# Placement of the second half's normalise, block finish, keys and values within the vector engine's MLP tap sequence, now derived from the tap order

A Trainium2 kernel in raw Bass, reviewed for correctness before it was run.

## The reference

~~~python
import numpy as np
import jax
import jax.numpy as jnp
def _softmax(x, axis=-1):
    return jax.nn.softmax(x, axis=axis)
def _gelu(x):
    return jax.nn.gelu(x, approximate=True)
def _silu(x):
    return jax.nn.silu(x)
def _sigmoid(x):
    return jax.nn.sigmoid(x)
def _layernorm(x, axis=-1, eps=1e-05):
    m = jnp.mean(x, axis=axis, keepdims=True)
    v = jnp.var(x, axis=axis, keepdims=True)
    return (x - m) / jnp.sqrt(v + eps)
def _scatter_add(tgt, idx, src, axis=0):
    return tgt.at[idx].add(src)
def _segment_sum(src, seg, n):
    return jax.ops.segment_sum(src, seg, n)
kernel_name = 'mk_conv_seq_d2_conv_nchw128_r4_f4dc82'
def setup_inputs(seed: int=0):
    np.random.seed(seed)
    _w = jnp.asarray
    def _rec_inputs():
        import jax
        import jax.numpy as jnp
        _gk = jax.random.key(seed)
        x = -0.0003929 + 0.9999 * jax.random.normal(jax.random.fold_in(_gk, 1), (32, 32, 16, 16), jnp.float32)
        return x
    x = _rec_inputs()
    def _L0_conv_setup():
        import jax, jax.numpy as jnp
        import numpy as np
        from jax import lax
        DIM = 32
        HEADS = 4
        MLP_RATIO = 4
        EPS = 1e-05
        def _conv(x, w, b, groups=1, pad=0):
            y = lax.conv_general_dilated(x, w, window_strides=(1, 1), padding=[(pad, pad), (pad, pad)], feature_group_count=groups, dimension_numbers=('NCHW', 'OIHW', 'NCHW'))
            return y + b[None, :, None, None]
        def _avg_pool_3s2p1(x):
            s = lax.reduce_window(x, 0.0, lax.add, (1, 1, 3, 3), (1, 1, 2, 2), [(0, 0), (0, 0), (1, 1), (1, 1)])
            return s / 9.0
        def _max_pool_2s2(x):
            return lax.reduce_window(x, -jnp.inf, lax.max, (1, 1, 2, 2), (1, 1, 2, 2), [(0, 0), (0, 0), (0, 0), (0, 0)])
        def _biasfree_ln(x, w):
            mu = jnp.mean(x, axis=1, keepdims=True)
            var = jnp.mean((x - mu) ** 2, axis=1, keepdims=True)
            return x / jnp.sqrt(var + EPS) * w[None, :, None, None]
        def _gelu(x):
            return jax.nn.gelu(x, approximate=False)
        def _elgca_attn(x, dw_w, dw_b, qkvl_w, qkvl_b):
            B, C, H, W = x.shape
            C2, C4 = (C // 2, C // 4)
            x1, x2 = (x[:, :C2], x[:, C2:])
            x1 = _gelu(_conv(x1, dw_w, dw_b, groups=C2, pad=1))
            x2 = _gelu(_conv(x2, qkvl_w, qkvl_b))
            x2 = x2.reshape(B, HEADS, C4, H, W)
            q = jnp.sum(x2[:, :HEADS - 3], axis=1)
            k = x2[:, HEADS - 3]
            v = x2[:, HEADS - 2].reshape(B, C4, H * W)
            lfeat = x2[:, HEADS - 1]
            qf = _avg_pool_3s2p1(q).reshape(B, C4, -1)
            kf = _max_pool_2s2(k).reshape(B, C4, -1)
            qk = jnp.einsum('bcn,bdn->bcd', qf, kf)
            attn = jnp.swapaxes(jax.nn.softmax(qk, axis=1), 1, 2)
            out = jnp.einsum('bcd,bdn->bcn', attn, v).reshape(B, C4, H, W)
            return jnp.concatenate([x1, lfeat, out], axis=1)
        def _elgca_mlp(x, fc1_w, fc1_b, pos_w, pos_b, fc2_w, fc2_b):
            h = _gelu(_conv(x, fc1_w, fc1_b))
            h = h + _gelu(_conv(h, pos_w, pos_b, groups=h.shape[1], pad=1))
            return _conv(h, fc2_w, fc2_b)
        key = jax.random.key(seed)
        ks = jax.random.split(key, 10)
        C = DIM
        C2, C4, CH = (C // 2, C // 4, C * MLP_RATIO)
        s = 0.05
        return {'x': jax.random.normal(ks[0], (32, C, 16, 16), dtype=jnp.float32), 'ln1_w': jnp.ones((C,), jnp.float32), 'ln2_w': jnp.ones((C,), jnp.float32), 'dw_w': jax.random.normal(ks[1], (C2, 1, 3, 3), jnp.float32) * s, 'dw_b': jnp.zeros((C2,), jnp.float32), 'qkvl_w': jax.random.normal(ks[2], (C4 * HEADS, C2, 1, 1), jnp.float32) * s, 'qkvl_b': jnp.zeros((C4 * HEADS,), jnp.float32), 'fc1_w': jax.random.normal(ks[3], (CH, C, 1, 1), jnp.float32) * s, 'fc1_b': jnp.zeros((CH,), jnp.float32), 'pos_w': jax.random.normal(ks[4], (CH, 1, 3, 3), jnp.float32) * s, 'pos_b': jnp.zeros((CH,), jnp.float32), 'fc2_w': jax.random.normal(ks[5], (C, CH, 1, 1), jnp.float32) * s, 'fc2_b': jnp.zeros((C,), jnp.float32)}
    _L0_conv_all = _L0_conv_setup()
    _L0_conv_in = {k: v for k, v in _L0_conv_all.items() if k in ('ln1_w', 'ln2_w', 'dw_w', 'dw_b', 'qkvl_w', 'qkvl_b', 'fc1_w', 'fc1_b', 'pos_w', 'pos_b', 'fc2_w', 'fc2_b')}
    del _L0_conv_all
    def _L1_conv_setup():
        import jax, jax.numpy as jnp
        import numpy as np
        B, C, H, W = (4, 32, 16, 16)
        key = jax.random.key(seed)
        ks = jax.random.split(key, 4)
        X = jax.random.normal(ks[0], (B, C, H, W), dtype=jnp.float32)
        Wq = jax.random.normal(ks[1], (C, C), dtype=jnp.float32) * 0.05
        Wk = jax.random.normal(ks[2], (C, C), dtype=jnp.float32) * 0.05
        Wv = jax.random.normal(ks[3], (C, C), dtype=jnp.float32) * 0.05
        bq = jnp.zeros((C,), dtype=jnp.float32)
        bk = jnp.zeros((C,), dtype=jnp.float32)
        bv = jnp.zeros((C,), dtype=jnp.float32)
        return {'X': X, 'Wq': Wq, 'bq': bq, 'Wk': Wk, 'bk': bk, 'Wv': Wv, 'bv': bv}
    _L1_conv_all = _L1_conv_setup()
    _L1_conv_in = {k: v for k, v in _L1_conv_all.items() if k in ('Wq', 'bq', 'Wk', 'bk', 'Wv', 'bv')}
    del _L1_conv_all
    return {'x': x, 'L0_conv_ln1_w': _L0_conv_in['ln1_w'], 'L0_conv_ln2_w': _L0_conv_in['ln2_w'], 'L0_conv_dw_w': _L0_conv_in['dw_w'], 'L0_conv_dw_b': _L0_conv_in['dw_b'], 'L0_conv_qkvl_w': _L0_conv_in['qkvl_w'], 'L0_conv_qkvl_b': _L0_conv_in['qkvl_b'], 'L0_conv_fc1_w': _L0_conv_in['fc1_w'], 'L0_conv_fc1_b': _L0_conv_in['fc1_b'], 'L0_conv_pos_w': _L0_conv_in['pos_w'], 'L0_conv_pos_b': _L0_conv_in['pos_b'], 'L0_conv_fc2_w': _L0_conv_in['fc2_w'], 'L0_conv_fc2_b': _L0_conv_in['fc2_b'], 'L1_conv_Wq': _L1_conv_in['Wq'], 'L1_conv_bq': _L1_conv_in['bq'], 'L1_conv_Wk': _L1_conv_in['Wk'], 'L1_conv_bk': _L1_conv_in['bk'], 'L1_conv_Wv': _L1_conv_in['Wv'], 'L1_conv_bv': _L1_conv_in['bv']}
def reference(x, L0_conv_ln1_w, L0_conv_ln2_w, L0_conv_dw_w, L0_conv_dw_b, L0_conv_qkvl_w, L0_conv_qkvl_b, L0_conv_fc1_w, L0_conv_fc1_b, L0_conv_pos_w, L0_conv_pos_b, L0_conv_fc2_w, L0_conv_fc2_b, L1_conv_Wq, L1_conv_bq, L1_conv_Wk, L1_conv_bk, L1_conv_Wv, L1_conv_bv):
    import jax
    import jax.numpy as jnp
    def _L0_conv_ref(x, ln1_w, ln2_w, dw_w, dw_b, qkvl_w, qkvl_b, fc1_w, fc1_b, pos_w, pos_b, fc2_w, fc2_b):
        import jax, jax.numpy as jnp
        import numpy as np
        from jax import lax
        DIM = 32
        HEADS = 4
        MLP_RATIO = 4
        EPS = 1e-05
        def _conv(x, w, b, groups=1, pad=0):
            y = lax.conv_general_dilated(x, w, window_strides=(1, 1), padding=[(pad, pad), (pad, pad)], feature_group_count=groups, dimension_numbers=('NCHW', 'OIHW', 'NCHW'))
            return y + b[None, :, None, None]
        def _avg_pool_3s2p1(x):
            s = lax.reduce_window(x, 0.0, lax.add, (1, 1, 3, 3), (1, 1, 2, 2), [(0, 0), (0, 0), (1, 1), (1, 1)])
            return s / 9.0
        def _max_pool_2s2(x):
            return lax.reduce_window(x, -jnp.inf, lax.max, (1, 1, 2, 2), (1, 1, 2, 2), [(0, 0), (0, 0), (0, 0), (0, 0)])
        def _biasfree_ln(x, w):
            mu = jnp.mean(x, axis=1, keepdims=True)
            var = jnp.mean((x - mu) ** 2, axis=1, keepdims=True)
            return x / jnp.sqrt(var + EPS) * w[None, :, None, None]
        def _gelu(x):
            return jax.nn.gelu(x, approximate=False)
        def _elgca_attn(x, dw_w, dw_b, qkvl_w, qkvl_b):
            B, C, H, W = x.shape
            C2, C4 = (C // 2, C // 4)
            x1, x2 = (x[:, :C2], x[:, C2:])
            x1 = _gelu(_conv(x1, dw_w, dw_b, groups=C2, pad=1))
            x2 = _gelu(_conv(x2, qkvl_w, qkvl_b))
            x2 = x2.reshape(B, HEADS, C4, H, W)
            q = jnp.sum(x2[:, :HEADS - 3], axis=1)
            k = x2[:, HEADS - 3]
            v = x2[:, HEADS - 2].reshape(B, C4, H * W)
            lfeat = x2[:, HEADS - 1]
            qf = _avg_pool_3s2p1(q).reshape(B, C4, -1)
            kf = _max_pool_2s2(k).reshape(B, C4, -1)
            qk = jnp.einsum('bcn,bdn->bcd', qf, kf)
            attn = jnp.swapaxes(jax.nn.softmax(qk, axis=1), 1, 2)
            out = jnp.einsum('bcd,bdn->bcn', attn, v).reshape(B, C4, H, W)
            return jnp.concatenate([x1, lfeat, out], axis=1)
        def _elgca_mlp(x, fc1_w, fc1_b, pos_w, pos_b, fc2_w, fc2_b):
            h = _gelu(_conv(x, fc1_w, fc1_b))
            h = h + _gelu(_conv(h, pos_w, pos_b, groups=h.shape[1], pad=1))
            return _conv(h, fc2_w, fc2_b)
        h = _biasfree_ln(x, ln1_w)
        h = _elgca_attn(h, dw_w, dw_b, qkvl_w, qkvl_b)
        out = h + x
        m = _biasfree_ln(out, ln2_w)
        m = _elgca_mlp(m, fc1_w, fc1_b, pos_w, pos_b, fc2_w, fc2_b)
        return out + m
    def _L1_conv_ref(X, Wq, bq, Wk, bk, Wv, bv):
        import jax, jax.numpy as jnp
        import numpy as np
        B, C, H, W = (4, 32, 16, 16)
        b, c, h, w = X.shape
        hw = h * w
        def proj(Wm, bias):
            y = jnp.einsum('bchw,oc->bohw', X, Wm) + bias[None, :, None, None]
            return y.reshape(b, c, hw).transpose(0, 2, 1)
        q = proj(Wq, bq)
        k = proj(Wk, bk)
        v = proj(Wv, bv)
        scores = jnp.einsum('bic,bjc->bij', q, k)
        a = jax.nn.softmax(scores, axis=1)
        x = jnp.einsum('bij,bjc->bic', a, v)
        x = x.transpose(0, 2, 1).reshape(b, c, h, w)
        return X + x
    def _gn(v, G=32, eps=1e-05):
        B_, C_, H_, W_ = v.shape
        g = v.reshape(B_, G, C_ // G, H_, W_)
        m = jnp.mean(g, axis=(2, 3, 4), keepdims=True)
        s = jnp.var(g, axis=(2, 3, 4), keepdims=True)
        return ((g - m) / jnp.sqrt(s + eps)).reshape(v.shape)
    def _ln_c(v, eps=1e-06):
        m = jnp.mean(v, axis=1, keepdims=True)
        s = jnp.var(v, axis=1, keepdims=True)
        return (v - m) / jnp.sqrt(s + eps)
    def _ln_t(v, eps=1e-05):
        m = jnp.mean(v, axis=-1, keepdims=True)
        s = jnp.var(v, axis=-1, keepdims=True)
        return (v - m) / jnp.sqrt(s + eps)
    def _to_tokens(v):
        B_, C_, H_, W_ = v.shape
        return v.reshape(B_, C_, H_ * W_).transpose(0, 2, 1)
    def _from_tokens(t, like):
        B_, C_, H_, W_ = like.shape
        return t.transpose(0, 2, 1).reshape(B_, C_, H_, W_)
    x = _L0_conv_ref(x, L0_conv_ln1_w, L0_conv_ln2_w, L0_conv_dw_w, L0_conv_dw_b, L0_conv_qkvl_w, L0_conv_qkvl_b, L0_conv_fc1_w, L0_conv_fc1_b, L0_conv_pos_w, L0_conv_pos_b, L0_conv_fc2_w, L0_conv_fc2_b)
    x = _L1_conv_ref(x, L1_conv_Wq, L1_conv_bq, L1_conv_Wk, L1_conv_bk, L1_conv_Wv, L1_conv_bv)
    return x
_drawn_inputs = setup_inputs
def setup_inputs(seed=0):
    import zlib
    import numpy as np
    out = dict(_drawn_inputs(seed))
    spreads = {'L0_conv_ln1_w': (1.0, 0.6),
     'L0_conv_ln2_w': (1.0, 0.6),
     'L0_conv_dw_b': (0.0, 0.1),
     'L0_conv_qkvl_b': (0.0, 0.407),
     'L0_conv_fc1_b': (0.0, 0.1),
     'L0_conv_pos_b': (0.0, 0.1),
     'L0_conv_fc2_b': (0.0, 0.1),
     'L1_conv_bq': (0.0, 0.8),
     'L1_conv_bk': (0.0, 0.427),
     'L1_conv_bv': (0.0, 0.1)}
    factors = {'L0_conv_pos_w': 8.0}
    for name, (base, spread) in spreads.items():
        noise = np.random.default_rng([zlib.crc32(name.encode()), seed]).standard_normal(out[name].shape)
        drawn = base * np.exp(spread * noise) if base else spread * noise
        out[name] = jnp.asarray(drawn.astype(out[name].dtype))
    for name, factor in factors.items():
        out[name] = (out[name] * factor).astype(out[name].dtype)
    return out
~~~

## The kernel before

This version passed the check below.

~~~python
from contextlib import ExitStack
import concourse.bass as bass
from concourse import mybir
ALU = mybir.AluOpType
ACT = mybir.ActivationFunctionType
F32 = mybir.dt.float32
AX_X = mybir.AxisListType.X
P = 128
C = 32
G = P // C
B = 32
SIDE = 16
NPIX = SIDE * SIDE
HALVES = 2
BH = B // G // HALVES
COLS = BH * NPIX
BANK = 512
NB = COLS // BANK
C2, C4 = C // 2, C // 4
HID = 128
ROW = SIDE + 1
PROWS = (SIDE + 2) * BH + 1
PADDED = PROWS * ROW
INNER = BH * ROW + 1
ROWS = SIDE * BH
PAIRS = BH // 2
CLASSES = 4
POOLED = NPIX // 4
UNITS = BH * G
TILES = HALVES * G
BATCH_ORDER = [0, 2, 1, 3]
LN_EPS = 1e-5
TAPS = [(dy, dx) for dy in (-1, 0, 1) for dx in (-1, 0, 1)]
CENTRE = 4
ATTN_TAP_ORDER = [4, 0, 1, 2, 3, 5, 6, 7, 8]
ATTN_PE_TAPS = 4
ATTN_DVE_TAPS = len(ATTN_TAP_ORDER) - ATTN_PE_TAPS
ATTN_STEPS = NB * ATTN_PE_TAPS
MLP_PE_TAPS = [3, 3, 3, 3, 3, 3, 3, 4]
def mlp_tap_order():
    order, tail = [], []
    for i in range(TILES):
        own = [(i, tap) for tap in range(MLP_PE_TAPS[i], 9)]
        lead = own[:len(own) // 2]
        for j in range(max(len(tail), len(lead))):
            order += tail[j:j + 1] + lead[j:j + 1]
        tail = own[len(own) // 2:]
    return order + tail
TAP_ORDER = mlp_tap_order()
DVE_AT = {"m1": 4, "X0": 31, "keys0": 33, "values0": 35}
TAPS_AFTER_UNIT = [0, 0, 1, 1, 1, 1, 1, 1, 1, 1, 1, 1, 0, 0, 0, 0]
CONV7_AT = (3, 6)
EXP_PARTS = [range(0, 3), range(3, 9), range(9, UNITS)]
AV_LAG = 9
TAPS_DONE = {at: n + 1 for n, at in enumerate(TAP_ORDER)}
def columns(sizes):
    at, out = 0, {}
    for name, n in sizes:
        out[name] = (at, at + n)
        at += n
    return out, at
FIRST_COLS, FIRST_N = columns([("centre", P), ("ident", P), ("mean", P), ("ln1_w", 1), ("ln2_w", 1)])
SECOND_COLS, SECOND_N = columns([
    ("attn_w", 9), ("attn_b", 1), ("qk_w", 2 * G * C4),
    ("qk_brow", 2 * G * C4), ("ones", P), ("pool", CLASSES * P), ("keep", P), ("is_v", 1),
    ("attn_taps", ATTN_PE_TAPS * P),
])
THIRD_COLS, THIRD_N = columns([
    ("fc1_w", G * HID), ("fc1_b", 1), ("mlp_taps", P * 9), ("pos_w", 9), ("pos_b", 1),
    ("fc2_w", C), ("fc2_b", 1), ("wq", P), ("wk", P), ("wv", P), ("bq", 1), ("bk", 1), ("bv", P),
    ("minus_own", G),
])
def build(nc, x_in, first_in, second_in, third_in, out):
    with ExitStack() as ctx:
        def sb(name, shape):
            return ctx.enter_context(nc.sbuf_tensor(name, shape, F32))
        def sem(name):
            return ctx.enter_context(nc.semaphore(name))
        def half_sems(name):
            return [sem(f"{name}{H}") for H in range(HALVES)]
        ps = ctx.enter_context(nc.psum_tensor("ps", [P, 8, BANK], F32))
        x = sb("x", [P, HALVES, COLS])
        first = sb("first", [P, FIRST_N])
        second = sb("second", [P, SECOND_N])
        third = sb("third", [P, THIRD_N])
        padded = sb("padded", [P, HALVES * (1 + G), PADDED])
        acc = sb("acc", [P, TILES, COLS])
        eps_col = sb("eps_col", [P, 1])
        qk_tok = sb("qk_tok", [P, HALVES, PAIRS * CLASSES * 2 * G * C4])
        kf = sb("kf", [P, HALVES, PAIRS, P])
        qf = sb("qf", [P, HALVES, PAIRS, G * C4])
        att = sb("att", [P, HALVES, BH, C4])
        att_max = sb("att_max", [P, HALVES, BH])
        att_sum = sb("att_sum", [P, HALVES, BH])
        att_inv = sb("att_inv", [P, HALVES, BH])
        att_blocks = sb("att_blocks", [P, HALVES, BH, P])
        mix_w = sb("mix_w", [P, HALVES, BH, P])
        res1 = sb("res1", [P, HALVES, COLS])
        skip = sb("skip", [P, HALVES, COLS])
        m = sb("m", [P, HALVES, COLS])
        X = sb("X", [P, HALVES, COLS])
        v_tok = sb("v_tok", [P, HALVES * BH, 2, G, C])
        prob = sb("prob", [P, 2, G, 2, NPIX])
        k_bias = sb("k_bias", [P, G])
        smin = sb("smin", [P, HALVES * UNITS, 2])
        psum_row = sb("psum_row", [P, HALVES * BH, 2, G])
        inv_row = sb("inv_row", [P, HALVES * BH, 2, G])
        y_out = sb("y_out", [P, HALVES * BH, NPIX])
        def attn_acc(H):
            return acc[:, G * H, :]
        def squares(H):
            return acc[:, G * H + 1, :]
        def rstd(H):
            return acc[:, G * H + 2, :]
        def norm_parity(H):
            return acc[:, G * H + 3, :].rearrange("p (k n) -> p k n", k=CLASSES)
        def k_split(H):
            lo = HALVES + G * H
            return padded[:, lo:lo + G, :].rearrange("p n c -> p (n c)")[:, 0:G * COLS].rearrange(
                "p (g c) -> p g c", g=G)
        def c1(name):
            return first[:, FIRST_COLS[name][0]:FIRST_COLS[name][1]]
        def c2(name):
            return second[:, SECOND_COLS[name][0]:SECOND_COLS[name][1]]
        def c3(name):
            return third[:, THIRD_COLS[name][0]:THIRD_COLS[name][1]]
        def big(H):
            return ps[:, 4 * H:4 * H + NB, :]
        def conv_banks(H):
            return ps[:, 4 * H + NB:4 * H + 2 * NB, :]
        def small(H, which):
            return ps[:, 4 * H + NB + which, :]
        def flat(banks):
            return banks.rearrange("p n c -> p (n c)")
        def tap_view(buf, tap, bank=None):
            dy, dx = TAPS[tap]
            off = INNER + dy * BH * ROW + dx
            n = ROWS if bank is None else ROWS // NB
            off += 0 if bank is None else bank * n * ROW
            return padded[:, buf, off:off + n * ROW].rearrange("p (r s) -> p r s", s=ROW)[:, :, 0:SIDE]
        def rows(ap):
            return ap.rearrange("p (r s) -> p r s", s=SIDE)
        def by_batch(ap):
            return ap.rearrange("p (y b s) -> p b y s", b=BH, s=SIDE)
        def score_bank(H, u):
            return u % 3 if H == 0 else (4, 5, 6, 0, 1, 2)[u % 6]
        SCORES_AHEAD = (3, 6)
        def av_bank(H, b):
            return 3 if H == 0 else (7, 3)[b % 2]
        x_loaded = half_sems("x_loaded")
        first_loaded, second_loaded, third_loaded = sem("first_loaded"), sem("second_loaded"), sem("third_loaded")
        eps_set, attn_border_zeroed, kf_zeroed, blocks_zeroed, mlp_border_zeroed = (
            sem("eps_set"), sem("attn_border_zeroed"), sem("kf_zeroed"), sem("blocks_zeroed"),
            sem("mlp_border_zeroed"))
        centred, squared, var_ready, log_ready, rstd_ready, normed = (
            half_sems("centred"), half_sems("squared"), half_sems("var_ready"), half_sems("log_ready"),
            half_sems("rstd_ready"), half_sems("normed"))
        parity_split, qk_proj, qk_gelu, k_pooled, q_pooled, q_scaled = (
            half_sems("parity_split"), half_sems("qk_proj"), half_sems("qk_gelu"), half_sems("k_pooled"),
            half_sems("q_pooled"), half_sems("q_scaled"))
        att_scores, att_exp_in, att_exp, att_placed, att_turned, mix_ready = (
            half_sems("att_scores"), half_sems("att_exp_in"), half_sems("att_exp"), half_sems("att_placed"),
            half_sems("att_turned"), half_sems("mix_ready"))
        attn_conv_pe, attn_gelu, mixed, res1_ready = (
            half_sems("attn_conv_pe"), half_sems("attn_gelu"), half_sems("mixed"), half_sems("res1_ready"))
        attn_sum, skip_ready = half_sems("attn_sum"), half_sems("skip_ready")
        fc1_done, hid_gelu, conv_pe, conv_sum, conv_gelu = (
            sem("fc1_done"), sem("hid_gelu"), sem("conv_pe"), sem("conv_sum"), sem("conv_gelu"))
        fc2_done, X_ready = half_sems("fc2_done"), half_sems("X_ready")
        q_proj, q_ready, k_proj, k_low_ready, k_ready, v_proj, v_ready = (
            half_sems("q_proj"), half_sems("q_ready"), half_sems("k_proj"), half_sems("k_low_ready"),
            half_sems("k_ready"), half_sems("v_proj"), half_sems("v_ready"))
        k_bias_ready = sem("k_bias_ready")
        scores_done, min_ready, exp_done, v_scaled, av_done, y_ready, stored = (
            sem("scores_done"), sem("min_ready"), sem("exp_done"), sem("v_scaled"), sem("av_done"),
            sem("y_ready"), sem("stored"))
        dve_chain = sem("dve_chain")
        block = ctx.enter_context(nc.Block())
        @block.sync
        def _(sp):
            for H in range(HALVES):
                sp.dma_start(x[:, H, :], x_in[:, H * COLS:(H + 1) * COLS]).then_inc(x_loaded[H], 16)
            sp.dma_start(second[:, :], second_in).then_inc(second_loaded, 16)
            sp.dma_start(third[:, :], third_in).then_inc(third_loaded, 16)
            for beta in range(HALVES * BH):
                sp.wait_ge(y_ready, beta + 1)
                sp.dma_start(out[:, beta * NPIX:(beta + 1) * NPIX], y_out[:, beta, :]).then_inc(stored, 16)
            sp.wait_ge(stored, 16 * HALVES * BH)
        @block.gpsimd
        def _(pool):
            def zero_border(lo, hi, zeroed):
                tiles = padded[:, lo:hi, :]
                last_rows = (PROWS - 1 - BH) * ROW
                pool.memset(tiles[:, :, 0:BH * ROW], 0.0).then_inc(zeroed, 1)
                pool.memset(tiles[:, :, last_rows:PADDED], 0.0).then_inc(zeroed, 1)
                pool.memset(tiles[:, :, BH * ROW:last_rows].rearrange("p n (r s) -> p n r s", s=ROW)[:, :, :, 0:1],
                            0.0).then_inc(zeroed, 1)
            pool.memset(eps_col[:, :], LN_EPS).then_inc(eps_set, 1)
            zero_border(0, HALVES, attn_border_zeroed)
            pool.memset(kf[:, :, :, :], 0.0).then_inc(kf_zeroed, 1)
            pool.memset(att_blocks[:, :, :, :], 0.0).then_inc(blocks_zeroed, 1)
            zero_border(HALVES, HALVES + TILES, mlp_border_zeroed)
            pool.wait_ge(third_loaded, 16)
            for H in range(HALVES):
                pool.wait_ge(res1_ready[H], 1)
                pool.tensor_scalar(skip[:, H, :].rearrange("p (b y s) -> p b y s", b=BH, s=SIDE),
                                   by_batch(res1[:, H, :]), c3("fc2_b"), None, ALU.add).then_inc(skip_ready[H], 1)
        @block.tensor
        def _(pe):
            def centre(ln, H, src):
                for n in range(NB):
                    last = pe.matmul(big(H)[:, n, :], c1("centre"), src[:, H, n * BANK:(n + 1) * BANK],
                                     start=True, stop=True)
                last.then_inc(centred[H], 1)
            def variance(ln, H):
                pe.wait_ge(squared[H], ln + 1)
                for n in range(NB):
                    last = pe.matmul(big(H)[:, n, :], c1("mean"), squares(H)[:, n * BANK:(n + 1) * BANK],
                                     start=True, stop=True)
                last.then_inc(var_ready[H], 1)
            def qk(H):
                pe.wait_ge(parity_split[H], 1)
                pe.matmul(small(H, 0), c2("ones")[0:1, :],
                          c2("qk_brow")[0:1, :].unsqueeze(1).to_broadcast([1, PAIRS * CLASSES, 2 * G * C4]),
                          start=True, stop=False)
                for pair in range(PAIRS):
                    for cl in range(CLASSES):
                        at = (pair * CLASSES + cl) * 2 * G * C4
                        last = pe.matmul(small(H, 0)[:, at:at + 2 * G * C4],
                                         norm_parity(H)[:, cl, pair * P:(pair + 1) * P],
                                         c2("qk_w"), start=False, stop=(pair, cl) == (PAIRS - 1, CLASSES - 1))
                last.then_inc(qk_proj[H], 1)
            def attn_conv(H, first_step, last_step):
                pe.wait_ge(normed[H], 1)
                for step in range(first_step, last_step):
                    n, i = step // ATTN_PE_TAPS, step % ATTN_PE_TAPS
                    last = pe.matmul(big(H)[:, n, :], c2("attn_taps")[:, i * P:(i + 1) * P],
                                     tap_view(H, ATTN_TAP_ORDER[i], n), start=i == 0, stop=i == ATTN_PE_TAPS - 1)
                if last_step == ATTN_STEPS:
                    last.then_inc(attn_conv_pe[H], 1)
            def pool_queries(H):
                pe.wait_ge(qk_gelu[H], 1)
                q_cols = qk_tok[:, H, :].rearrange("p (a k w d) -> p a k w d", a=PAIRS, k=CLASSES, w=2)
                for cl in range(CLASSES):
                    last = pe.matmul(small(H, 1)[:, 64:64 + PAIRS * G * C4], c2("pool")[:, cl * P:(cl + 1) * P],
                                     q_cols[:, :, cl, 0, :], start=cl == 0, stop=cl == CLASSES - 1)
                last.then_inc(q_pooled[H], 1)
            def channel_scores(H):
                pe.wait_ge(k_pooled[H], 1)
                pe.wait_ge(q_scaled[H], 1)
                for b in BATCH_ORDER:
                    pair, half = b // 2, b % 2
                    lo = POOLED * half
                    last = pe.matmul(small(H, half)[:, 128 + pair * G * C4:128 + (pair + 1) * G * C4],
                                     kf[lo:lo + POOLED, H, pair, :], qf[lo:lo + POOLED, H, pair, :],
                                     start=True, stop=True)
                last.then_inc(att_scores[H], 1)
            def turn(H):
                pe.wait_ge(att_placed[H], 1)
                for b in range(BH):
                    last = pe.transpose(small(H, 0)[:, b * P:(b + 1) * P], att_blocks[:, H, b, :], c1("ident"))
                last.then_inc(att_turned[H], 1)
            def mix(H):
                pe.wait_ge(mix_ready[H], 1)
                pe.wait_ge(attn_gelu[H], 1)
                for s, b in enumerate(BATCH_ORDER):
                    at = b * NPIX
                    last = pe.matmul(big(H)[:, at // BANK, at % BANK:at % BANK + NPIX], mix_w[:, H, s, :],
                                     by_batch(attn_acc(H))[:, b, :, :], start=True, stop=True)
                last.then_inc(mixed[H], 1)
            def centre2(H):
                pe.wait_ge(res1_ready[H], 1)
                centre(1, H, res1)
            def fc1(i):
                H, g = i // G, i % G
                if g == 0:
                    pe.wait_ge(normed[H], 2)
                else:
                    pe.wait_ge(hid_gelu, i)
                w = c3("fc1_w")[:, g * HID:(g + 1) * HID]
                for n in range(NB):
                    last = pe.matmul(big(H)[:, n, :], w, m[:, H, n * BANK:(n + 1) * BANK], start=True, stop=True)
                last.then_inc(fc1_done, 1)
            def conv(i, banks=range(NB)):
                H, g = i // G, i % G
                pe.wait_ge(hid_gelu, i + 1)
                if g >= 1:
                    pe.wait_ge(conv_sum, TAPS_DONE[i - 1, MLP_PE_TAPS[i - 1]])
                for n in banks:
                    for tap in range(MLP_PE_TAPS[i]):
                        last = pe.matmul(conv_banks(H)[:, n, :], c3("mlp_taps")[:, tap * P:(tap + 1) * P],
                                         tap_view(HALVES + i, tap, n), start=tap == 0,
                                         stop=tap == MLP_PE_TAPS[i] - 1)
                if banks[-1] == NB - 1:
                    last.then_inc(conv_pe, 1)
            def fc2(H):
                pe.wait_ge(conv_gelu, G * (H + 1))
                for n in range(NB):
                    for part in range(2):
                        for g in range(G):
                            i = G * H + g
                            h = padded[:, HALVES + i, INNER:INNER + ROWS * ROW].rearrange(
                                "p (y b s) -> p b y s", b=BH, s=ROW)[:, :, :, 0:SIDE]
                            rhs = (h, by_batch(acc[:, i, :]))[part][:, 2 * n:2 * n + 2, :, :]
                            last = pe.matmul(big(H)[C * g:C * (g + 1), n, :], c3("fc2_w"), rhs,
                                             start=part == 0, stop=part == 1)
                last.then_inc(fc2_done[H], 1)
            def channel_proj(name, done, H, banks):
                for n in range(NB):
                    last = pe.matmul(banks[:, n, :], c3(name), X[:, H, n * BANK:(n + 1) * BANK],
                                     start=True, stop=True)
                last.then_inc(done[H], 1)
            def queries_and_keys(H):
                pe.wait_ge(X_ready[H], 1)
                channel_proj("wq", q_proj, H, big(H))
                channel_proj("wk", k_proj, H, conv_banks(H))
            def values(H):
                if H == 0:
                    pe.wait_ge(q_ready[0], 1)
                else:
                    pe.wait_ge(exp_done, UNITS)
                for b in range(BH):
                    for jt in range(2):
                        at = (2 * b + jt) * P
                        last = pe.matmul(ps[:, at // BANK, at % BANK:at % BANK + P],
                                         X[:, H, at:at + P], c3("wv"),
                                         start=True, stop=True)
                last.then_inc(v_proj[H], 1)
            def scores(H, u):
                b, g = u // G, u % G
                ahead = SCORES_AHEAD[H]
                if u == 0:
                    pe.wait_ge(q_ready[H], 1)
                    pe.wait_ge(k_ready[H], 1)
                    if H == 0:
                        pe.wait_ge(v_ready[0], 1)
                if H == 1 and u == 3:
                    pe.wait_ge(v_ready[1], 1)
                if u >= ahead:
                    pe.wait_ge(exp_done, UNITS * H + u - ahead + 1)
                for jt in range(2):
                    at = b * NPIX + jt * P
                    last = pe.matmul(ps[:, score_bank(H, u), jt * NPIX:(jt + 1) * NPIX],
                                     k_split(H)[:, g, at:at + P], m[:, H, b * NPIX:(b + 1) * NPIX],
                                     start=True, stop=True)
                last.then_inc(scores_done, 1)
            def weighted_values(H, b):
                beta = BH * H + b
                pe.wait_ge(v_scaled, beta + 1)
                if beta > 0 and (H, b) != (1, 0):
                    pe.wait_ge(y_ready, beta if H == 0 else max(BH, beta - 1))
                for jt in range(2):
                    for g in range(G):
                        last = pe.matmul(ps[C * g:C * (g + 1), av_bank(H, b), 0:NPIX], v_tok[:, beta, jt, g, :],
                                         prob[:, beta % 2, g, jt, :], start=jt == 0, stop=jt == 1)
                last.then_inc(av_done, 1)
            pe.wait_ge(first_loaded, 16)
            for H in range(HALVES):
                pe.wait_ge(x_loaded[H], 16)
                centre(0, H, x)
                variance(0, H)
            pe.wait_ge(second_loaded, 16)
            pe.wait_ge(attn_border_zeroed, 3)
            attn_conv(0, 0, 2)
            qk(0)
            attn_conv(0, 2, 4)
            pool_queries(0)
            attn_conv(0, 4, 5)
            pe.wait_ge(kf_zeroed, 1)
            channel_scores(0)
            attn_conv(0, 5, ATTN_STEPS)
            qk(1)
            pe.wait_ge(blocks_zeroed, 1)
            turn(0)
            attn_conv(1, 0, 2)
            pool_queries(1)
            attn_conv(1, 2, 3)
            mix(0)
            attn_conv(1, 3, 6)
            channel_scores(1)
            centre2(0)
            attn_conv(1, 6, ATTN_STEPS)
            variance(1, 0)
            turn(1)
            pe.wait_ge(third_loaded, 16)
            pe.wait_ge(mlp_border_zeroed, 3)
            mix(1)
            fc1(0)
            centre2(1)
            conv(0)
            variance(1, 1)
            fc1(1)
            fc1(2)
            conv(1)
            fc1(3)
            conv(2)
            fc1(4)
            conv(3)
            fc1(5)
            conv(4)
            fc1(6)
            conv(5)
            fc2(0)
            queries_and_keys(0)
            conv(6, range(0, 1))
            values(0)
            conv(6, range(1, NB))
            fc1(7)
            for u in range(UNITS):
                scores(0, u)
                if u == CONV7_AT[0]:
                    conv(7, range(0, 1))
                if u == CONV7_AT[1]:
                    conv(7, range(1, NB))
                if u >= 6 and u % G == 2:
                    weighted_values(0, (u - 6) // G)
            weighted_values(0, BH - 1)
            fc2(1)
            queries_and_keys(1)
            values(1)
            for u in range(UNITS):
                scores(1, u)
                if u >= AV_LAG and (u - AV_LAG) % G == 0:
                    weighted_values(1, (u - AV_LAG) // G)
            for b in range((UNITS - 1 - AV_LAG) // G + 1, BH):
                weighted_values(1, b)
        @block.scalar
        def _(act):
            def square(ln, H):
                act.wait_ge(centred[H], ln + 1)
                act.activation(squares(H), flat(big(H)), ACT.Square).then_inc(squared[H], 1)
            def inverse_root(ln, H):
                act.wait_ge(var_ready[H], ln + 1)
                act.activation(rstd(H), flat(big(H)), ACT.Ln, bias=eps_col[:, :]).then_inc(log_ready[H], 1)
                act.wait_ge(log_ready[H], ln + 1)
                act.activation(rstd(H), rstd(H), ACT.Exp, scale=-0.5).then_inc(rstd_ready[H], 1)
            def split_parities(H):
                act.wait_ge(normed[H], 1)
                whole = padded[:, H, INNER:INNER + ROWS * ROW].rearrange("p (y b s) -> p b y s", b=BH, s=ROW)
                for cl in range(CLASSES):
                    last = act.activation(
                        norm_parity(H)[:, cl, :].rearrange("p (b i j) -> p b i j", b=BH, j=SIDE // 2),
                        whole[:, :, cl // 2::2, cl % 2:SIDE:2], ACT.Copy)
                last.then_inc(parity_split[H], 1)
            def qk_act(H):
                act.wait_ge(qk_proj[H], 1)
                act.activation(qk_tok[:, H, :], small(H, 0), ACT.Gelu).then_inc(qk_gelu[H], 1)
            def scale_queries(H):
                act.wait_ge(q_pooled[H], 1)
                act.activation(qf[:, H, :, :].rearrange("p a d -> p (a d)"),
                               small(H, 1)[:, 64:64 + PAIRS * G * C4], ACT.Copy, scale=1.0 / 9.0
                               ).then_inc(q_scaled[H], 1)
            def channel_exp(H):
                act.wait_ge(att_exp_in[H], 1)
                act.activation(att[:, H, :, :], att[:, H, :, :], ACT.Exp).then_inc(att_exp[H], 1)
            def attn_act(H):
                act.wait_ge(second_loaded, 16)
                act.wait_ge(attn_sum[H], ATTN_DVE_TAPS + 1)
                act.activation(attn_acc(H), attn_acc(H), ACT.Gelu, bias=c2("attn_b")).then_inc(attn_gelu[H], 1)
            def hidden(i):
                act.wait_ge(fc1_done, i + 1)
                act.activation(tap_view(HALVES + i, CENTRE), rows(flat(big(i // G))),
                               ACT.Gelu, bias=c3("fc1_b")).then_inc(hid_gelu, 1)
            def conv_act(i):
                act.wait_ge(conv_sum, TAPS_DONE[i, 8])
                act.activation(acc[:, i, :], acc[:, i, :], ACT.Gelu, bias=c3("pos_b")).then_inc(conv_gelu, 1)
            def queries(H):
                act.wait_ge(q_proj[H], 1)
                act.activation(m[:, H, :], flat(big(H)), ACT.Identity, bias=c3("bq")).then_inc(q_ready[H], 1)
            def high_keys(H):
                act.wait_ge(k_bias_ready, 1)
                act.wait_ge(k_low_ready[H], 1)
                for g in range(2, G):
                    last = act.activation(k_split(H)[:, g, :], flat(conv_banks(H)),
                                          ACT.Identity, scale=c3("minus_own")[:, g:g + 1], bias=k_bias[:, g:g + 1])
                last.then_inc(k_ready[H], 1)
            def pixel_exp(H, units):
                for u in units:
                    b, g = u // G, u % G
                    beta, unit = BH * H + b, UNITS * H + u
                    act.wait_ge(min_ready, unit + 1)
                    if g == 0 and beta >= 2:
                        act.wait_ge(av_done, beta - 1)
                    for jt in range(2):
                        last = act.activation(prob[:, beta % 2, g, jt, :],
                                              ps[:, score_bank(H, u), jt * NPIX:(jt + 1) * NPIX],
                                              ACT.Exp, scale=-1.0, bias=smin[:, unit, jt:jt + 1],
                                              accum_out=psum_row[:, beta, jt, g:g + 1])
                    last.then_inc(exp_done, 1)
            act.dma_start(first[:, :], first_in).then_inc(first_loaded, 16)
            act.preload_act_table_set("natural_log_exp_and_others")
            act.wait_ge(eps_set, 1)
            square(0, 0)
            inverse_root(0, 0)
            square(0, 1)
            split_parities(0)
            inverse_root(0, 1)
            split_parities(1)
            act.preload_act_table_set("gelu_and_others")
            qk_act(0)
            scale_queries(0)
            act.preload_act_table_set("natural_log_exp_and_others")
            channel_exp(0)
            act.preload_act_table_set("gelu_and_others")
            qk_act(1)
            attn_act(0)
            scale_queries(1)
            act.preload_act_table_set("natural_log_exp_and_others")
            channel_exp(1)
            square(1, 0)
            inverse_root(1, 0)
            act.preload_act_table_set("gelu_and_others")
            attn_act(1)
            act.wait_ge(third_loaded, 16)
            hidden(0)
            square(1, 1)
            act.preload_act_table_set("natural_log_exp_and_others")
            inverse_root(1, 1)
            act.preload_act_table_set("gelu_and_others")
            hidden(1)
            hidden(2)
            conv_act(0)
            hidden(3)
            hidden(4)
            conv_act(1)
            hidden(5)
            conv_act(2)
            hidden(6)
            conv_act(3)
            queries(0)
            high_keys(0)
            hidden(7)
            for i, units in enumerate(EXP_PARTS):
                conv_act(G + i)
                act.preload_act_table_set("natural_log_exp_and_others")
                pixel_exp(0, units)
                act.preload_act_table_set("gelu_and_others")
            conv_act(TILES - 1)
            act.preload_act_table_set("natural_log_exp_and_others")
            queries(1)
            high_keys(1)
            pixel_exp(1, range(UNITS))
        @block.vector
        def _(dve):
            count = [0]
            def link(ins):
                count[0] += 1
                ins.then_inc(dve_chain, 1)
                dve.wait_ge(dve_chain, count[0])
            def attn_taps(H, js):
                for j in js:
                    tap = ATTN_TAP_ORDER[ATTN_PE_TAPS + j]
                    w = c2("attn_w")[:, tap:tap + 1]
                    if j == 0:
                        dve.wait_ge(normed[H], 1)
                        dve.tensor_scalar(rows(attn_acc(H)), tap_view(H, tap), w, None, ALU.mult
                                          ).then_inc(attn_sum[H], 1)
                    else:
                        dve.wait_ge(attn_sum[H], j)
                        dve.scalar_tensor_tensor(out=rows(attn_acc(H)), in0=tap_view(H, tap), scalar=w,
                                                 in1=rows(attn_acc(H)), op0=ALU.mult, op1=ALU.add
                                                 ).then_inc(attn_sum[H], 1)
            def add_pe_taps(H):
                dve.wait_ge(attn_conv_pe[H], 1)
                dve.wait_ge(attn_sum[H], ATTN_DVE_TAPS)
                dve.tensor_tensor(attn_acc(H), attn_acc(H), flat(big(H)), ALU.add).then_inc(attn_sum[H], 1)
            def pool_keys(H):
                dve.wait_ge(qk_gelu[H], 1)
                k_cols = qk_tok[:, H, :].rearrange("p (a k w g d) -> p a w g d k", a=PAIRS, k=CLASSES, w=2, g=G)
                for pair in range(PAIRS):
                    ins = dve.tensor_reduce(
                        kf[:, H, pair, :].rearrange("p (g s) -> p g s", g=G)[:, :, C - C4:C],
                        k_cols[:, pair, 1, :, :, :], AX_X, ALU.max)
                ins.then_inc(k_pooled[H], 1)
            def softmax_in(H):
                dve.wait_ge(att_scores[H], 1)
                blocks = conv_banks(H)[:, :, 128:128 + PAIRS * G * C4].rearrange(
                    "p h (a g d) -> p h a g d", a=PAIRS, g=G)
                for g in range(G):
                    ins = dve.tensor_copy(
                        att[C * g:C * (g + 1), H, :, :].rearrange("p (h a) d -> p h a d", h=2),
                        blocks[C * g:C * (g + 1), :, :, g, :])
                link(ins)
                link(dve.tensor_reduce(att_max[:, H, :], att[:, H, :, :], AX_X, ALU.max))
                dve.tensor_tensor(att[:, H, :, :], att[:, H, :, :],
                                  att_max[:, H, :].unsqueeze(2).to_broadcast([P, BH, C4]), ALU.subtract
                                  ).then_inc(att_exp_in[H], 1)
            def softmax_out(H):
                dve.wait_ge(att_exp[H], 1)
                link(dve.tensor_reduce(att_sum[:, H, :], att[:, H, :, :], AX_X, ALU.add))
                link(dve.reciprocal(att_inv[:, H, :], att_sum[:, H, :]))
                link(dve.tensor_scalar(att_inv[:, H, :], att_inv[:, H, :], c2("is_v"), None, ALU.mult))
                for g in range(G):
                    sl = slice(C * g, C * (g + 1))
                    ins = dve.tensor_tensor(att_blocks[sl, H, :, C * (g + 1) - C4:C * (g + 1)], att[sl, H, :, :],
                                            att_inv[sl, H, :].unsqueeze(2).to_broadcast([C, BH, C4]), ALU.mult)
                ins.then_inc(att_placed[H], 1)
            def mix_weights(H):
                dve.wait_ge(att_turned[H], 1)
                dve.tensor_tensor(mix_w[:, H, :, :], small(H, 0).rearrange("p (b c) -> p b c", b=BH),
                                  c2("keep").unsqueeze(1).to_broadcast([P, BH, P]), ALU.add
                                  ).then_inc(mix_ready[H], 1)
            def residual(H):
                dve.wait_ge(mixed[H], 1)
                dve.tensor_tensor(by_batch(res1[:, H, :]),
                                  big(H).rearrange("p n (b y s) -> p (n b) y s", y=SIDE, s=SIDE),
                                  by_batch(x[:, H, :]), ALU.add).then_inc(res1_ready[H], 1)
            def normalise(H):
                dve.wait_ge(rstd_ready[H], 2)
                dve.wait_ge(res1_ready[H], 1)
                dve.scalar_tensor_tensor(out=m[:, H, :], in0=res1[:, H, :], scalar=c1("ln2_w"),
                                         in1=rstd(H), op0=ALU.mult, op1=ALU.mult).then_inc(normed[H], 1)
            def conv_taps(first_step, last_step):
                for i, tap in TAP_ORDER[first_step:last_step]:
                    if tap == MLP_PE_TAPS[i]:
                        dve.wait_ge(conv_pe, i + 1)
                        so_far = flat(conv_banks(i // G))
                    else:
                        dve.wait_ge(conv_sum, TAPS_DONE[i, tap - 1])
                        so_far = acc[:, i, :]
                    dve.scalar_tensor_tensor(out=rows(acc[:, i, :]), in0=tap_view(HALVES + i, tap),
                                             scalar=c3("pos_w")[:, tap:tap + 1], in1=rows(so_far),
                                             op0=ALU.mult, op1=ALU.add).then_inc(conv_sum, 1)
            def finish_block(H):
                dve.wait_ge(fc2_done[H], 1)
                dve.wait_ge(skip_ready[H], 1)
                dve.tensor_tensor(X[:, H, :], flat(big(H)), skip[:, H, :], ALU.add).then_inc(X_ready[H], 1)
            def keys(H):
                dve.wait_ge(k_proj[H], 1)
                for g in range(2):
                    ins = dve.tensor_scalar(k_split(H)[:, g, :], flat(conv_banks(H)),
                                            c3("bk"), c3("minus_own")[:, g:g + 1], ALU.add, ALU.mult)
                ins.then_inc(k_low_ready[H], 1)
            def values(H):
                dve.wait_ge(v_proj[H], 1)
                dve.tensor_tensor(v_tok[:, H * BH:(H + 1) * BH, :, :, :].rearrange("p b j g c -> p (b j) (g c)"),
                                  ps[:, 0:NB, :].rearrange("p n (t c) -> p (n t) c", c=P),
                                  c3("bv").unsqueeze(1).to_broadcast([P, 2 * BH, P]), ALU.add
                                  ).then_inc(v_ready[H], 1)
            def minima(H, u):
                unit = UNITS * H + u
                dve.wait_ge(scores_done, unit + 1)
                dve.tensor_reduce(smin[:, unit, :],
                                  ps[:, score_bank(H, u), :].rearrange("p (t i) -> p t i", t=2),
                                  AX_X, ALU.min).then_inc(min_ready, 1)
            def scale_values(H, b):
                beta = BH * H + b
                dve.wait_ge(exp_done, G * (beta + 1))
                dve.wait_ge(v_ready[H], 1)
                link(dve.reciprocal(inv_row[:, beta, :, :], psum_row[:, beta, :, :]))
                v = v_tok[:, beta, :, :, :].rearrange("p j g c -> p (j g) c")
                dve.tensor_tensor(v, v, inv_row[:, beta, :, :].rearrange("p j g -> p (j g)").unsqueeze(2)
                                  .to_broadcast([P, 2 * G, C]), ALU.mult).then_inc(v_scaled, 1)
            def finish(H, b):
                beta = BH * H + b
                dve.wait_ge(av_done, beta + 1)
                dve.tensor_tensor(y_out[:, beta, :], ps[:, av_bank(H, b), 0:NPIX],
                                  X[:, H, b * NPIX:(b + 1) * NPIX], ALU.add).then_inc(y_ready, 1)
            def normalise_input(H):
                dve.wait_ge(x_loaded[H], 16)
                dve.wait_ge(first_loaded, 16)
                dve.wait_ge(rstd_ready[H], 1)
                dve.scalar_tensor_tensor(out=tap_view(H, CENTRE), in0=rows(x[:, H, :]), scalar=c1("ln1_w"),
                                         in1=rows(rstd(H)), op0=ALU.mult, op1=ALU.mult
                                         ).then_inc(normed[H], 1)
            normalise_input(0)
            dve.wait_ge(second_loaded, 16)
            dve.wait_ge(attn_border_zeroed, 3)
            attn_taps(0, range(0, 2))
            normalise_input(1)
            attn_taps(0, range(2, ATTN_DVE_TAPS))
            dve.wait_ge(kf_zeroed, 1)
            pool_keys(0)
            attn_taps(1, range(0, 1))
            softmax_in(0)
            attn_taps(1, range(1, 2))
            dve.wait_ge(blocks_zeroed, 1)
            softmax_out(0)
            attn_taps(1, range(2, 3))
            mix_weights(0)
            add_pe_taps(0)
            pool_keys(1)
            attn_taps(1, range(3, ATTN_DVE_TAPS))
            residual(0)
            softmax_in(1)
            softmax_out(1)
            add_pe_taps(1)
            mix_weights(1)
            normalise(0)
            residual(1)
            dve.wait_ge(third_loaded, 16)
            dve.wait_ge(mlp_border_zeroed, 3)
            dve.tensor_scalar(k_bias[:, :], c3("minus_own"), c3("bk"), None, ALU.mult).then_inc(k_bias_ready, 1)
            conv_taps(0, DVE_AT["m1"])
            normalise(1)
            conv_taps(DVE_AT["m1"], DVE_AT["X0"])
            finish_block(0)
            conv_taps(DVE_AT["X0"], DVE_AT["keys0"])
            keys(0)
            conv_taps(DVE_AT["keys0"], DVE_AT["values0"])
            values(0)
            at = DVE_AT["values0"]
            for u in range(UNITS):
                minima(0, u)
                if u >= 5 and u % G == 1:
                    scale_values(0, u // G - 1)
                if u >= 8 and u % G == 0:
                    finish(0, u // G - 2)
                conv_taps(at, at + TAPS_AFTER_UNIT[u])
                at += TAPS_AFTER_UNIT[u]
            conv_taps(at, at + 2)
            at += 2
            scale_values(0, BH - 1)
            finish(0, BH - 2)
            conv_taps(at, len(TAP_ORDER))
            finish(0, BH - 1)
            finish_block(1)
            keys(1)
            values(1)
            for u in range(UNITS):
                minima(1, u)
                if u >= 6 and u % G == 2:
                    scale_values(1, (u - 6) // G)
                if u >= 11 and u % G == 3:
                    finish(1, (u - 11) // G)
            scale_values(1, BH - 1)
            finish(1, BH - 2)
            finish(1, BH - 1)
def kernel(x, L0_conv_ln1_w, L0_conv_ln2_w, L0_conv_dw_w, L0_conv_dw_b, L0_conv_qkvl_w, L0_conv_qkvl_b,
           L0_conv_fc1_w, L0_conv_fc1_b, L0_conv_pos_w, L0_conv_pos_b, L0_conv_fc2_w, L0_conv_fc2_b,
           L1_conv_Wq, L1_conv_bq, L1_conv_Wk, L1_conv_bk, L1_conv_Wv, L1_conv_bv):
    import numpy as np
    import concourse.bacc as bacc
    from concourse.bass_utils import run_bass_kernel_spmd
    f = np.float32
    def arr(a):
        return np.asarray(a)
    def tiled(a):
        return np.tile(arr(a).reshape(-1, 1), (G, 1))
    def blocks(w):
        w = arr(w)
        out = np.zeros((P, P), f)
        for g in range(G):
            out[C * g:C * (g + 1), C * g:C * (g + 1)] = w
        return out
    def diagonal(v):
        out = np.zeros((len(v), len(v)), f)
        out[np.arange(len(v)), np.arange(len(v))] = v
        return out
    slot = np.arange(P) % C
    centre = blocks(np.eye(C, dtype=f) - f(1) / f(C))
    ident = np.eye(P, dtype=f)
    mean = blocks(np.full((C, C), f(1) / f(C)))
    side2 = SIDE // 2
    pool = np.zeros((P, CLASSES, P), f)
    for cl in range(CLASSES):
        for half in range(2):
            for i in range(side2):
                for j in range(side2):
                    for a in ((i,) if cl // 2 == 0 else (i - 1, i)):
                        for b in ((j,) if cl % 2 == 0 else (j - 1, j)):
                            if a >= 0 and b >= 0:
                                pool[half * POOLED + a * side2 + b, cl, half * POOLED + i * side2 + j] = 1
    keep = diagonal((slot < C - C4).astype(f))
    is_v = (slot >= C - C4).astype(f).reshape(P, 1)
    minus_own = np.where(np.arange(P)[:, None] // C == np.arange(G)[None, :], f(-1), f(0)).astype(f)
    ones = np.zeros((P, P), f)
    ones[0] = 1
    dw = arr(L0_conv_dw_w).reshape(C2, 9)
    wall = arr(L0_conv_qkvl_w).reshape(4, C4, C2)
    ball = arr(L0_conv_qkvl_b).reshape(4, C4)
    taps = []
    for tap in ATTN_TAP_ORDER[:ATTN_PE_TAPS]:
        w = np.zeros((C, C), f)
        w[:C2, :C2] = diagonal(dw[:, tap])
        if tap == CENTRE:
            w[C2:, C2:C2 + C4] = wall[3].T
            w[C2:, C2 + C4:] = wall[2].T
        taps.append(blocks(w))
    attn_w = np.zeros((C, 9), f)
    attn_w[:C2] = dw
    attn_b = np.concatenate([arr(L0_conv_dw_b), ball[3], ball[2]])
    qk_w = np.zeros((P, 2, G, C4), f)
    qk_brow = np.zeros((P, 2, G, C4), f)
    for g in range(G):
        for which in range(2):
            qk_w[C * g + C2:C * (g + 1), which, g] = wall[which].T
            qk_brow[0, which, g] = ball[which]
    fc1 = arr(L0_conv_fc1_w).reshape(HID, C).T
    fc1_w = np.zeros((P, G, HID), f)
    for g in range(G):
        fc1_w[C * g:C * (g + 1), g] = fc1
    pos = arr(L0_conv_pos_w).reshape(HID, 9)
    def side_by_side(cols, n, **parts):
        out = np.zeros((P, n), f)
        for name, (a, b) in cols.items():
            out[:, a:b] = parts[name].reshape(P, b - a)
        return out
    first = side_by_side(FIRST_COLS, FIRST_N, centre=centre, ident=ident, mean=mean,
                         ln1_w=tiled(L0_conv_ln1_w), ln2_w=tiled(L0_conv_ln2_w))
    second = side_by_side(SECOND_COLS, SECOND_N, attn_taps=np.concatenate(taps, 1), attn_w=np.tile(attn_w, (G, 1)),
                          attn_b=tiled(attn_b), qk_w=qk_w, qk_brow=qk_brow, ones=ones, pool=pool, keep=keep,
                          is_v=is_v)
    third = side_by_side(THIRD_COLS, THIRD_N, fc1_w=fc1_w, fc1_b=arr(L0_conv_fc1_b),
                         mlp_taps=np.concatenate([diagonal(pos[:, t]) for t in range(9)], 1), pos_w=pos,
                         pos_b=arr(L0_conv_pos_b), fc2_w=arr(L0_conv_fc2_w).reshape(C, HID).T,
                         fc2_b=tiled(L0_conv_fc2_b), wq=blocks(arr(L1_conv_Wq).T), wk=blocks(arr(L1_conv_Wk).T),
                         wv=blocks(arr(L1_conv_Wv).T), bq=tiled(L1_conv_bq), bk=tiled(L1_conv_bk),
                         bv=np.broadcast_to(np.tile(arr(L1_conv_bv), G), (P, P)),
                         minus_own=minus_own)
    xs = arr(x).reshape(G, HALVES, BH, C, SIDE, SIDE).transpose(0, 3, 1, 4, 2, 5).reshape(P, HALVES * COLS)
    nc = bacc.Bacc("TRN2", target_bir_lowering=False, num_devices=1)
    arrays = {"x_in": np.ascontiguousarray(xs), "first_in": first, "second_in": second, "third_in": third}
    args = [nc.dram_tensor(n, a.shape, F32, kind="ExternalInput").ap() for n, a in arrays.items()]
    args.append(nc.dram_tensor("y", (P, HALVES * COLS), F32, kind="ExternalOutput").ap())
    build(nc, *args)
    r = run_bass_kernel_spmd(nc, [arrays], core_ids=[0])
    y = np.asarray(r.results[0]["y"]).reshape(G, C, HALVES, BH, SIDE, SIDE)
    return y.transpose(0, 2, 3, 1, 4, 5).reshape(B, C, SIDE, SIDE)
~~~

## The change

The points at which the vector engine leaves the MLP depthwise taps for other work were literal numbers tied to one tap split. The change computes them from `TAPS_DONE`. The second half's normalise now follows tile 0's last tap, and the first half's block finish, keys and values follow tile 3's last tap at offsets of 4, 6 and 8. The schedule should then follow `MLP_PE_TAPS` by itself, and tile 0's GELU can start before the normalise takes the engine.

~~~diff
--- before.py
+++ after.py
@@ -46,14 +46,15 @@
             order += tail[j:j + 1] + lead[j:j + 1]
         tail = own[len(own) // 2:]
     return order + tail
 TAP_ORDER = mlp_tap_order()
-DVE_AT = {"m1": 4, "X0": 31, "keys0": 33, "values0": 35}
+TAPS_DONE = {at: n + 1 for n, at in enumerate(TAP_ORDER)}
+DVE_AT = {"m1": TAPS_DONE[0, 8], "X0": TAPS_DONE[3, 8] + 4, "keys0": TAPS_DONE[3, 8] + 6,
+          "values0": TAPS_DONE[3, 8] + 8}
 TAPS_AFTER_UNIT = [0, 0, 1, 1, 1, 1, 1, 1, 1, 1, 1, 1, 0, 0, 0, 0]
 CONV7_AT = (3, 6)
 EXP_PARTS = [range(0, 3), range(3, 9), range(9, UNITS)]
 AV_LAG = 9
-TAPS_DONE = {at: n + 1 for n, at in enumerate(TAP_ORDER)}
 def columns(sizes):
     at, out = 0, {}
     for name, n in sizes:
         out[name] = (at, at + n)
~~~

## The check

The check is the build for the chip, then a run in the instruction-level simulator with its race detector on. The run must end, and the outputs must be finite and agree with the reference within bounds. The ways it can end:

A. it passes
B. a data race: two accesses to the same memory (SBUF, PSUM or DRAM) that nothing orders, a PSUM bank conflict among them
C. a semaphore race: a wait that different increments can meet, or an increment or clear that is not ordered with a wait and can change what the wait sees
D. deadlock or hang: instructions wait on each other for ever, whether the build finds the cycle, the simulator stops, or the run times out
E. NaN or inf turns up in an output or on the way
F. wrong values: finite, but they differ from the reference by more than the check allows
G. a read of memory that was never written or still holds another tile's data, or an access out of bounds
H. the build refuses the kernel: no space, an operand or instruction that the hardware rules do not allow, or a check of the builder such as low-precision accumulation
I. the chip stops the program with an error

## The review, before the run

**The numbers.** Tiles 0 to 6 give the vector engine 6 taps each and tile 7 gives it 5, so there are 47 taps. The interleave gives these `TAPS_DONE` values:
- [0,8]=8, [3,8]=26, [4,8]=32, [5,3]=29.
- [6,3]=35, [5,8]=38, [6,8]=44, [7,8]=47.

`DVE_AT` moves from m1=4, X0=31, keys0=33, values0=35 to 8, 30, 32, 34. Moving the `TAPS_DONE` definition up is harmless, because `TAP_ORDER` already exists there.

**m1 = 8.** The first eight taps now include (1,3), which waits for `conv_pe` 2.
- On PE, `variance(1, 1)`, `fc1(1)`, `fc1(2)` and `conv(1)` come before `fc1(4)`, the first reader of `normed[1]` at 2. On ACT, `inverse_root(1, 1)` and `hidden(1)` need no normalise. There is no cycle.
- `rstd(1)` is `acc[:, 6, :]`, first overwritten by tap 35, long after the normalise. `m[:, 1, :]` has no earlier reader.
- `big(1)` is rewritten only after `normed[1]`, which follows ACT's read of it. Safe.

**X0 = 30, keys0 = 32.**
- `fc2(0)` needs `conv_gelu` 4, hence 26 taps. Safe.
- `conv(6)` needs `conv_sum` 29, and 30 taps are done before `finish_block(0)`. Safe.
- `keys(0)` and, behind it, `high_keys(0)` overwrite padded tiles 0 to 3, whose last tap is 26. Their `fc2(0)` reads precede `k_proj`. Safe.
- `conv_act(4)` needs 32 taps, which are done before `keys(0)`. Safe.

**PSUM in the first score loop.** Banks 0 and 1 are released by `v_ready[0]`; banks 2 and 3 are released by `k_ready[0]`. These orderings do not change. Shapes, dtypes, operands and arithmetic are also untouched, and no read becomes uninitialised.

**values0 = 34, the place that deserves the least trust.** `at = DVE_AT["values0"]` is the starting point for `TAPS_AFTER_UNIT`, which is still a literal list beginning 0, 0, 1, 1, 1. `EXP_PARTS` is still literal too, with its second part starting at unit 3. One tap fewer beforehand therefore means one tap fewer at every point of the loop.

ACT places `conv_act(5)` before `pixel_exp(0, range(3, 9))`. That call waits for `conv_sum` at `TAPS_DONE[5, 8]` = 38. Until it passes, only units 0, 1 and 2 are exponentiated and `exp_done` stays at 3.

The vector engine, trip by trip:
- After units 0 and 1: 34 taps.
- After unit 2: 35, tap (6,3). `conv_pe` 7 is available, since PE finishes `conv(6)` before the scores.
- After unit 3: 36. After unit 4: 37.
- Unit 5: `minima(0, 5)` passes, because `scores(0, 5)` needs only `exp_done` 3. Then `if u >= 5 and u % G == 1:` calls `scale_values(0, 0)`, which waits for `exp_done` ≥ `G * (beta + 1)` = 4. Tap 38, (5,8), is issued only after this call, by `conv_taps(at, at + TAPS_AFTER_UNIT[u])`.

The cycle: the vector engine waits for `exp_done` 4, which unit 3 on ACT would supply. ACT waits in `conv_act(5)` for `conv_sum` 38, which the vector engine would supply from behind its own wait. `conv_sum` stands at 37.

PE cannot help. It stops in `scores(0, 6)` on `exp_done` ≥ 4, and SP waits for `y_ready`. In the old version 35 + 3 = 38 taps were done at this point, so the margin was exactly zero.

**Could another fault come earlier?** `conv(7, range(0, 1))` after unit 3 needs `conv_sum` 35, which is met after unit 2. `conv_sum` has only the vector engine as producer, and every dependent tap still waits on its predecessor's count. No race or bank conflict appears before the stall. The tail, now with tap 47 in the last `conv_taps(at, len(TAP_ORDER))`, would be consistent, but it is never reached.

Chances: A 3%, B 1%, C 1%, D 93%, E 0.5%, F 0.5%, G 0.5%, H 0.3%, I 0.2%.

Forecast: D.

## The result

The version deadlocked.

~~~text
DeadlockException: Deadlock detected!
simulate(): machine quiescent with 26 timeline(s) still parked — deadlock:
  core 0 I-1100: parked on SemWait { wait: SyncWait { sync_type: semaphore, id: 96, ant_name: Some("barrier_Pool_Activation_PE_DVE_SP_gather"), wait_mode: sem_ge_imm, wait_value: Some(4), wait_reg: None }, receive_overhead_ns: 8 }
  core 0 I-346: parked on DeviceAcquire { device: Engine { engine: PE, component: WAIT_STAGE }, role: OTHER, parts: DeviceParts { mask: 65535, mode: 0 } }
  core 0 I-346: parked on SemWait { wait: SyncWait { sync_type: semaphore, id: 184, ant_name: Some("exp_done"), wait_mode: sem_ge_imm, wait_value: Some(4), wait_reg: None }, receive_overhead_ns: 29 }
  core 0 I-347: parked on DeviceAcquire { device: Engine { engine: PE, component: WAIT_STAGE }, role: OTHER, parts: DeviceParts { mask: 65535, mode: 0 } }
  core 0 I-349: parked on DeviceAcquire { device: Engine { engine: PE, component: WAIT_STAGE }, role: OTHER, parts: DeviceParts { mask: 65535, mode: 0 } }
  core 0 I-57: parked on SemWait { wait: SyncWait { sync_type: semaphore, id: 187, ant_name: Some("y_ready"), wait_mode: sem_ge_imm, wait_value: Some(1), wait_reg: None }, receive_overhead_ns: 0 }
  core 0 I-644: parked on SemWait { wait: SyncWait { sync_type: semaphore, id: 161, ant_name: Some("conv_sum"), wait_mode: sem_ge_imm, wait_value: Some(38), wait_reg: None }, receive_overhead_ns: 8 }
  core 0 I-645: parked on DeviceAcquire { device: Engine { engine: Activation, component: WAIT_STAGE }, role: OTHER, parts: DeviceParts { mask: 65535, mode: 0 } }
  core 0 I-647: parked on DeviceAcquire { device: Engine { engine: Activation, component: WAIT_STAGE }, role: OTHER, parts: DeviceParts { mask: 65535, mode: 0 } }
  core 0 I-648: parked on DeviceAcquire { device: Engine { engine: Activation, component: WAIT_STAGE }, role: OTHER, parts: DeviceParts { mask: 65535, mode: 0 } }
  core 0 I-650: parked on DeviceAcquire { device: Engine { engine: Activation, component: WAIT_STAGE }, role: OTHER, parts: DeviceParts { mask: 65535, mode: 0 } }
  core 0 I-651: parked on DeviceAcquire { device: Engine { engine: Activation, component: WAIT_STAGE }, role: OTHER, parts: DeviceParts { mask: 65535, mode: 0 } }
  core 0 I-653: parked on DeviceAcquire { device: Engine { engine: Activation, component: WAIT_STAGE }, role: OTHER, parts: DeviceParts { mask: 65535, mode: 0 } }
  core 0 I-654: parked on DeviceAcquire { device: Engine { engine: Activation, component: ISSUE_QUEUE }, role: OTHER, parts: DeviceParts { mask: 65535, mode: 0 } }
[cut]
~~~

## The repair

A later version passed the same check. Against the failing version:

~~~diff
--- before.py
+++ after.py
@@ -36,7 +36,7 @@
 ATTN_PE_TAPS = 4
 ATTN_DVE_TAPS = len(ATTN_TAP_ORDER) - ATTN_PE_TAPS
 ATTN_STEPS = NB * ATTN_PE_TAPS
-MLP_PE_TAPS = [3, 3, 3, 3, 3, 3, 3, 4]
+MLP_PE_TAPS = [2, 2, 2, 2, 3, 3, 3, 4]
 def mlp_tap_order():
     order, tail = [], []
     for i in range(TILES):
~~~

## Why

**The fault.** The change lowers `values0` from 35 to 34 through `"values0": TAPS_DONE[3, 8] + 8`, since `TAPS_DONE[3, 8]` is 26. That number also starts the tap count of the first score loop, through `at = DVE_AT["values0"]`. The loop's allowance, `TAPS_AFTER_UNIT`, and the scalar engine's split, `EXP_PARTS`, stay literal. `TAP_ORDER` did not change, so tile 5's last tap is still number 38.

**Code order on the scalar engine.** After `pixel_exp(0, range(0, 3))` has raised `exp_done` to 3, a table preload and then `conv_act(5)` come next. It waits on `conv_sum` for `TAPS_DONE[5, 8]`, which is 38. Unit 3's exponential, which would raise `exp_done` to 4, comes after that wait.

**Code order on the vector engine.** The loop begins with 34 taps done. Units 0 and 1 add none. Units 2, 3 and 4 add one each, which gives 37. In the trip for unit 5, `minima(0, u)` passes because `scores(0, 5)` needs only `exp_done` 3. Next comes `scale_values(0, 0)`, which waits for `exp_done` at 4. The `conv_taps(at, at + TAPS_AFTER_UNIT[u])` of the same trip, which would issue tap 38, stands after that call.

So the scalar engine waits for tap 38, which sits behind the vector engine's wait. The vector engine waits for the fourth exponential, which sits behind the scalar engine's wait. The version before had 35 + 3 = 38 taps at this point, with nothing to spare.

**The tool's lines.** The wait for `conv_sum` at 38 is `conv_act(5)`; no other scalar wait uses that value. The PE's wait for `exp_done` at 4 is `scores(0, 6)`, since 6 − 3 + 1 = 4. The wait for `y_ready` at 1 is the first output store. The PE and SP are downstream victims.

**The repair.** It leaves every changed line of `DVE_AT` in place and sets `MLP_PE_TAPS` to `[2, 2, 2, 2, 3, 3, 3, 4]`. The first four tiles now have seven vector taps each, and the total is 51. Recounting the order gives these values:
- `TAPS_DONE[3, 8]` is 31, so `values0` is 39.
- `TAPS_DONE[5, 8]` is 42.
- After unit 4 the count is 39 + 3 = 42, so the tap that releases `conv_act(5)` is issued before the vector engine's wait in `scale_values(0, 0)`.

What matters is the distance from (3,8) to (5,8). The code can cover 8 + 3 = 11 taps before the wait. The failing order needed 38 − 26 = 12, and the repaired one needs 42 − 31 = 11.

The distance shrinks because tile 3 now has a tail of four taps against tile 4's lead of three. Tap (4,5) therefore lands before (3,8) instead of after it. By this arithmetic only the fourth entry removes the cycle. The first three entries move both counts equally and have no part in it; that entry alone was not run.

The cycle is really gone in the repaired version, not hidden from the check. Its margin is again zero, and the `+ 8` and the two literal lists are still not tied to tile 5's count. Starting the loop at 35 in the failing version would also give 38 by the same count (not run).

**Not settled.** The vector engine's parked line is not among the printed lines, and the value of `conv_sum` is not printed. Its place and the count of 37 come from the code.

## On a chip

A chip would stall too: the scalar and vector engines each work through their own program in order, and neither of the two waits can ever be met. This rests on the code's order and on the Trainium skill's page "Debugging Trainium Hangs", which lists an unsatisfiable set of semaphore waits as a cause of kernel hangs; no chip run is shown.

## The review in hindsight

The review was right. The deciding step was to treat `values0` as the starting value of the loop's tap count and not only as a position: "`at = DVE_AT["values0"]` is the starting point for `TAPS_AFTER_UNIT`". It then counted taps unit by unit and noticed that, inside the unit 5 trip, `scale_values` stands before `conv_taps`. That order makes 37 and not 38 the count at the wait.

Its predicted waits match the printed ones: `conv_sum` 38 on the scalar engine, `exp_done` 4 on the PE and `y_ready` on SP. It also computed that the old schedule had no spare tap, which explains why a shift of one was enough. No real flaw shows in the part that decided the forecast.

## What to carry to other kernels

When a literal schedule position is replaced by a formula, evaluate the formula and compare it with the old number. Then find every other place that starts counting from it. If companion tables stay literal, recount each cross-engine wait downstream with real numbers, including the order of calls inside one loop trip. A schedule that passes may have a margin of zero, so a shift of one step can close a cycle.
